# A change to a kernel

A Trainium2 kernel in raw Bass. Each change is traced through the code before it is run; then its result is given, and at the end why.

## The inputs

From the reference program:

~~~python
kernel_name = 'mk_dlrm_tower_d1_rec_r8_b8f143'
~~~

The reference program's inputs, by name, type and shape:

~~~text
dense_ctx: float32 [2048, 16]
ids: int32 [2048, 39]
tbl_0: float32 [1000, 32]
tbl_1: float32 [125000, 32]
tbl_2: float32 [12500, 32]
tbl_3: float32 [12500, 32]
tbl_4: float32 [1000, 32]
tbl_5: float32 [1250, 32]
tbl_6: float32 [1000, 32]
tbl_7: float32 [1000, 32]
tbl_8: float32 [12500, 32]
tbl_9: float32 [1000, 32]
tbl_10: float32 [1000, 32]
tbl_11: float32 [1000, 32]
tbl_12: float32 [1250, 32]
tbl_13: float32 [125000, 32]
tbl_14: float32 [1000, 32]
tbl_15: float32 [1000, 32]
tbl_16: float32 [125000, 32]
tbl_17: float32 [1250, 32]
tbl_18: float32 [125000, 32]
tbl_19: float32 [1250, 32]
tbl_20: float32 [1250, 32]
tbl_21: float32 [125000, 32]
tbl_22: float32 [125000, 32]
tbl_23: float32 [12500, 32]
tbl_24: float32 [1000, 32]
tbl_25: float32 [12500, 32]
tbl_26: float32 [1000, 32]
tbl_27: float32 [125000, 32]
tbl_28: float32 [1250, 32]
tbl_29: float32 [1000, 32]
tbl_30: float32 [1000, 32]
tbl_31: float32 [1000, 32]
tbl_32: float32 [1250, 32]
tbl_33: float32 [1000, 32]
tbl_34: float32 [1250, 32]
tbl_35: float32 [1250, 32]
tbl_36: float32 [1250, 32]
tbl_37: float32 [1000, 32]
tbl_38: float32 [12500, 32]
W_top1: float32 [757, 512]
b_top1: float32 [512]
W_top2: float32 [512, 256]
b_top2: float32 [256]
W_top3: float32 [256, 1]
L0_rec_w: float32 [32, 741, 32]
~~~

## The kernel

This version passes the check below.

~~~python
import numpy as np
import concourse.bass as bass
from concourse import mybir
from contextlib import ExitStack
P = 128
F = 39
D = 32
B = 2048
NB = 512
NT = B // NB
TPG = NB // P
C = P // D
NG = -(-F // C)
DENSE = 16
H1, H2 = 512, 256
PAIRS = F * (F - 1) // 2
def fields_in(g):
    return min(C, F - C * g)
def plan():
    units, steps, first_step = [], [], []
    for g in range(NG):
        first_step.append(len(steps))
        start = len(units)
        for gi in range(g + 1):
            js = range(C * g, C * g + fields_in(g))
            for j in js if gi < g else reversed(js):
                if C * gi < j:
                    units.append((g, gi, j))
        for u in range(start, len(units), 2):
            steps.append(list(range(u, min(u + 2, len(units)))))
    first_step.append(len(steps))
    return units, steps, first_step
UNITS, STEPS, FIRST_STEP = plan()
NU, NS = len(UNITS), len(STEPS)
STEP_OF = {u: n for n, us in enumerate(STEPS) for u in us}
UPT = P // C
NZ = -(-(PAIRS + DENSE) // P)
def place_sums():
    free = [(t, v % 4, C * (v // 4)) for t in range(NZ) for v in range(UPT)
            if not (t == NZ - 1 and v % 4 == 0 and C * (v // 4) < DENSE)]
    places, behind_two, behind_three = [], None, None
    for g, gi, j in UNITS:
        n = min(C, j - C * gi)
        if n == 1 and behind_three:
            place, behind_three = behind_three, None
        elif n == 2 and behind_two and behind_two[0] == free[0][0]:
            place, behind_two = behind_two, None
        else:
            place = free.pop(0)
            tile, quad, row = place
            if n == 2:
                behind_two = (tile, quad, row + 2)
            if n == 3 or (n == 2 and fields_in(g) < C):
                behind_three = (tile, quad, row + 3)
                behind_two = behind_two if n == 3 else None
        places.append(place)
    return places
PLACES = place_sums()
WP = 8
NP = NU // WP
SELW = 2 * D - 1
R = 5
assert NU % WP == 0 and NG % R == 0 and NG % 2 == 0
LEAD = 9
SPLIT_LAG = 0
def bring(steps_ahead, chunks_ahead):
    places = {}
    for g in range(2, NG):
        places.setdefault(max(FIRST_STEP[max(g - chunks_ahead, 1)], FIRST_STEP[g] - steps_ahead), []).append(g)
    return places
BRING_FIRST = bring(8, 1)
BRING = bring(LEAD, 2)
def at(t, per_group, n):
    return per_group * t + n
MLP = ([(1, m, k) for m in range(H1 // P) for k in range(NZ)]
       + [(2, m, k) for m in range(H2 // P) for k in range(H1 // P)]
       + [(3, 0, k) for k in range(H2 // P)])
LAYER_INPUTS = {1: NZ, 2: H1 // P, 3: H2 // P}
ITEM = {(1, m): m for m in range(H1 // P)} | {(2, m): H1 // P + m for m in range(H2 // P)} | {(3, 0): H1 // P + H2 // P}
NI = len(ITEM)
def mlp_pieces(batch):
    done = batch * 3 // 2
    return MLP[done:(batch + 1) * 3 // 2]
def last_step_with(gi):
    return max(STEP_OF[u] for u in range(NU) if UNITS[u][1] == gi)
def last_step_of_tile(tile):
    return max(STEP_OF[u] for u in range(NU) if PLACES[u][0] == tile)
def pieces_for(g):
    def needed(x):
        return -(-(STEPS[FIRST_STEP[x + 1] - 1][-1] + 1) // WP) if x >= 0 else 0
    return range(needed(g - 1), needed(g))
def tower(nc, tables, ids, dense, w, w1, b1, w2, b2, w3, sel_in, ident_in, y):
    F32, F32R, I32 = mybir.dt.float32, mybir.dt.float32r, mybir.dt.int32
    ALU, ACT = mybir.AluOpType, mybir.ActivationFunctionType
    IDX_A = 5 * C
    with ExitStack() as ctx:
        def sb(name, shape, dt=F32):
            return ctx.enter_context(nc.sbuf_tensor(name, shape, dt))
        def sem(name):
            return ctx.enter_context(nc.semaphore(name))
        w4 = sb("w4", [P, NU, P], F32R)
        e_rows = sb("e_rows", [P, R, TPG, P])
        eT = sb("eT", [P, NG, NB])
        parts = sb("parts", [P, 2, 2, NB], F32R)
        e4 = sb("e4", [P, 2, C, NB], F32R)
        prod = sb("prod", [P, 4, 2, NB])
        zT = sb("zT", [P, NZ, NB])
        h1 = sb("h1", [P, H1 // P, NB])
        w1s = sb("w1s", [P, NZ, H1])
        w2s = sb("w2s", [P, H1 // P, H2])
        w3s = sb("w3s", [P, H2 // P])
        b1s = sb("b1s", [P, H1 // P])
        b2s = sb("b2s", [P, H2 // P])
        sel = sb("sel", [P, SELW])
        ident = sb("ident", [P, P])
        dense_g = sb("dense_g", [P, TPG, DENSE])
        idx_a = sb("idx_a", [P, IDX_A * TPG], I32)
        idx_b = sb("idx_b", [P, (F - IDX_A) * TPG], I32)
        stage = h1[:, :, :].rearrange("p m n -> p (m n)").rearrange("p (s n) -> p s n", s=2)
        h2 = zT[:, NZ - H2 // P:NZ, :]
        y_sb = h1[0:1, 0, :]
        scratch = nc.dram_tensor("scratch", (2, C, 2, D, NB), F32, kind="Internal").ap()
        u_ps = ctx.enter_context(nc.psum_tensor("u_ps", [P, 2, 2, NB], F32))
        z_ps = ctx.enter_context(nc.psum_tensor("z_ps", [P, 2, NB], F32))
        t_ps = ctx.enter_context(nc.psum_tensor("t_ps", [P, NB], F32))
        m_ps = ctx.enter_context(nc.psum_tensor("m_ps", [P, NB], F32))
        s_const = sem("s_const")
        s_mlpw = sem("s_mlpw")
        s_idxa = sem("s_idxa")
        s_idxb = sem("s_idxb")
        s_dense = sem("s_dense")
        s_rows = [sem(f"s_rows{r}") for r in range(R)]
        s_tp = sem("s_tp")
        s_eh = sem("s_eh")
        s_et = sem("s_et")
        s_el = sem("s_el")
        s_scr = sem("s_scr")
        s_e4 = [sem("s_e40"), sem("s_e41")]
        s_stage = [sem("s_stage0"), sem("s_stage1")]
        s_wh = sem("s_wh")
        s_wl = sem("s_wl")
        s_held = sem("s_held")
        s_pad = sem("s_pad")
        s_u = sem("s_u")
        s_mul = sem("s_mul")
        s_red = sem("s_red")
        s_z = sem("s_z")
        s_zc = sem("s_zc")
        s_m = sem("s_m")
        s_mc = sem("s_mc")
        s_y = sem("s_y")
        ROWS = 16 * TPG
        E4 = 16 * 2
        E4_GROUP = E4 * NG // 2
        def rows_count(g):
            return ROWS * sum(fields_in(x) for x in range(g % R, g + 1, R))
        def rows_group(g):
            return rows_count(NG - R + g % R)
        def e4_count(g):
            return E4 * (g // 2 + 1)
        def hold(eng):
            eng.sem_inc(s_held, 1)
        block = ctx.enter_context(nc.Block())
        @block.gpsimd
        def _(pool):
            def group(t, first):
                for g in range(NG):
                    if g == 0:
                        pool.wait_ge(s_idxa, at(t, 16, 16))
                        hold(pool)
                    if C * g == IDX_A:
                        pool.wait_ge(s_idxb, at(t, 16, 16))
                        hold(pool)
                    if not first or g >= R:
                        pool.wait_ge(s_tp, at(t, NG, g - R + 1))
                        hold(pool)
                    for q in range(fields_in(g)):
                        f = C * g + q
                        idx, col = (idx_a, f * TPG) if f < IDX_A else (idx_b, (f - IDX_A) * TPG)
                        for n in range(TPG):
                            pool.indirect_dma_start(
                                e_rows[:, g % R, n, D * q:D * q + D], None, tables[f],
                                bass.IndirectOffsetOnAxis(ap=idx[:, col + n:col + n + 1], axis=0),
                            ).then_inc(s_rows[g % R], 16)
            group(0, True)
            with pool.Fori(1, NT) as t:
                group(t, False)
        @block.sync
        def _(sp):
            def load_piece(k):
                if k >= NP:
                    return
                if k >= 2:
                    sp.wait_ge(s_wl, k - 1)
                for r in range(4):
                    sp.dma_start(stage[D * r:D * r + D, k % 2, :],
                                 w[:, k * WP * P:(k + 1) * WP * P]).then_inc(s_stage[k % 2], 16)
            def stack_chunk(t, g, first):
                nj = fields_in(g)
                here = scratch[g % 2, 0:nj]
                if not first or g >= 2:
                    sp.wait_ge(s_e4[g % 2], at(t, E4_GROUP, e4_count(g) - E4))
                    hold(sp)
                sp.wait_ge(s_eh, at(t, NG, g + 1))
                hold(sp)
                sp.dma_start(here[:, 0], parts[0:D * nj, g % 2, 0, :].bitcast(F32)).then_inc(s_scr, 16)
                sp.wait_ge(s_el, at(t, NG, g + 1))
                hold(sp)
                sp.dma_start(here[:, 1], parts[0:D * nj, g % 2, 1, :].bitcast(F32)).then_inc(s_scr, 16)
                if not first or g >= 2:
                    sp.wait_ge(s_u, at(t, NS, FIRST_STEP[g - 1] if g >= 2 else FIRST_STEP[NG - 1 + g] - NS))
                    hold(sp)
                sp.wait_ge(s_scr, at(t, 32 * NG, 32 * (g + 1)))
                hold(sp)
                for r in range(2):
                    sp.dma_start(e4[2 * D * r:2 * D * (r + 1), g % 2, 0:nj, :].bitcast(F32),
                                 here.rearrange("j h a n -> (h a) j n")).then_inc(s_e4[g % 2], 16)
            def group(t, first):
                if not first:
                    sp.wait_ge(s_z, at(t, 1, 0))
                    hold(sp)
                    sp.wait_ge(s_tp, at(t, NG, 0))
                    hold(sp)
                dense_rows = dense[0:1] if first else dense[bass.ds(t, 1)]
                idx_rows = ids[0:1] if first else ids[bass.ds(t, 1)]
                next_rows = ids[1:2] if first else ids[bass.ds(t + 1, 1)]
                sp.dma_start(idx_b[:, :], idx_rows[:, :, IDX_A * TPG:].rearrange("t p n -> p (t n)")).then_inc(s_idxb, 16)
                sp.dma_start(dense_g[:, :, :], dense_rows.rearrange("t p n d -> p (t n) d")).then_inc(s_dense, 16)
                for g in range(NG):
                    if first:
                        for k in pieces_for(g):
                            load_piece(k + 2)
                    stack_chunk(t, g, first)
                    if C * (g + 1) == IDX_A:
                        sp.dma_start(idx_a[:, :], next_rows[:, :, 0:IDX_A * TPG].rearrange("t p n -> p (t n)")).then_inc(s_idxa, 16)
            sp.dma_start(idx_a[:, :], ids[0, :, 0:IDX_A * TPG]).then_inc(s_idxa, 16)
            sp.dma_start(ident[:, :], ident_in).then_inc(s_const, 16)
            load_piece(0)
            sp.dma_start(sel[:, :], sel_in).then_inc(s_const, 16)
            load_piece(1)
            group(0, True)
            with sp.Fori(1, NT) as t:
                group(t, False)
            sp.wait_ge(s_idxa, 16 * (NT + 1))
        @block.tensor
        def _(pe):
            def transpose_chunk(t, g, first):
                pe.wait_ge(s_rows[g % R], at(t, rows_group(g), rows_count(g)))
                if not first or g >= 1:
                    pe.wait_ge(s_et, at(t, NG, g))
                n = D * fields_in(g)
                for b in range(TPG):
                    last = nc.tensor.transpose(t_ps[0:n, b * P:b * P + P], e_rows[:, g % R, b, 0:n], ident[:, :])
                last.then_inc(s_tp, 1)
            def interact(t, n, first):
                g = UNITS[STEPS[n][0]][0]
                if n in FIRST_STEP:
                    pe.wait_ge(s_e4[g % 2], at(t, E4_GROUP, e4_count(g)))
                    if first:
                        pe.wait_ge(s_wl, max(pieces_for(g), default=0) + 1)
                if n >= 2:
                    pe.wait_ge(s_mul, at(t, NS, n - 1))
                for i, u in enumerate(STEPS[n]):
                    last = nc.tensor.matmul(u_ps[:, n % 2, i, :], w4[:, u, :], e4[:, g % 2, UNITS[u][2] - C * g, :],
                                            start=True, stop=True)
                last.then_inc(s_u, 1)
            def reduce(t, batch, first):
                pe.wait_ge(s_mul, at(t, NS, batch[-1] + 1))
                for n in batch:
                    for i, u in enumerate(STEPS[n]):
                        tile, quad, row = PLACES[u]
                        opens = (tile, quad) not in [x[:2] for x in PLACES[:u]]
                        closes = (tile, quad) not in [x[:2] for x in PLACES[u + 1:]] and (tile, quad) != (NZ - 1, 0)
                        if tile >= 2 and tile not in [x[0] for x in PLACES[:u]]:
                            pe.wait_ge(s_zc, at(t, NZ, tile - 1))
                        last = nc.tensor.matmul(z_ps[D * quad:D * quad + D, tile % 2, :],
                                                sel[:, D - 1 - row:2 * D - 1 - row], prod[:, n % 4, i, :],
                                                start=opens, stop=closes, skip_group_check=True)
                    last.then_inc(s_red, 1)
            def add_dense(t):
                pe.wait_ge(s_dense, at(t, 16, 16))
                for b in range(TPG):
                    last = nc.tensor.matmul(z_ps[0:DENSE, (NZ - 1) % 2, b * P:b * P + P], dense_g[:, b, :],
                                            ident[:, :], start=False, stop=b == TPG - 1, skip_group_check=True)
                last.then_inc(s_z, 1)
            def mlp_piece(t, layer, m, k):
                if (layer, m, k) == (1, 0, 0):
                    pe.wait_ge(s_mlpw, 16 * 5)
                    pe.wait_ge(s_zc, at(t, NZ, NZ))
                elif k == 0:
                    pe.wait_ge(s_mc, at(t, NI, ITEM[layer, m]))
                stop = k == LAYER_INPUTS[layer] - 1
                if layer == 1:
                    last = nc.tensor.matmul(m_ps[:, :], w1s[:, k, m * P:m * P + P], zT[:, k, :], start=k == 0, stop=stop)
                elif layer == 2:
                    last = nc.tensor.matmul(m_ps[:, :], w2s[:, k, m * P:m * P + P], h1[:, k, :], start=k == 0, stop=stop)
                else:
                    last = nc.tensor.matmul(m_ps[0:1, :], w3s[:, k:k + 1], h2[:, k, :], start=k == 0, stop=stop)
                if stop:
                    last.then_inc(s_m, 1)
            def group(t, first):
                transpose_chunk(t, 0, first)
                transpose_chunk(t, 1, first)
                for n in range(0, NS + 2, 2):
                    for x in range(n, min(n + 2, NS)):
                        for g in (BRING_FIRST if first else BRING).get(x, ()):
                            transpose_chunk(t, g, first)
                        interact(t, x, first)
                    if not first:
                        for piece in mlp_pieces(n // 2):
                            mlp_piece(t - 1, *piece)
                    if n >= 2:
                        reduce(t, range(n - 2, min(n, NS)), first)
                add_dense(t)
            pe.wait_ge(s_const, 32)
            group(0, True)
            with pe.Fori(1, NT) as t:
                group(t, False)
            for piece in MLP:
                mlp_piece(NT - 1, *piece)
        @block.scalar
        def _(act):
            def take_chunk(t, g, first):
                n = D * fields_in(g)
                if not first or g >= 2:
                    act.wait_ge(s_scr, at(t, 32 * NG, 32 * (g - 1)))
                act.wait_ge(s_tp, at(t, NG, g + 1))
                nc.scalar.copy(parts[0:n, g % 2, 0, :], t_ps[0:n, :]).then_inc(s_eh, 1)
                if not first:
                    act.wait_ge(s_mul, at(t, NS, last_step_with(g) + 1 - NS))
                nc.scalar.copy(eT[0:n, g, :], t_ps[0:n, :]).then_inc(s_et, 1)
            def weights_high(k):
                act.wait_ge(s_stage[k % 2], 64 * (k // 2 + 1))
                nc.scalar.copy(w4[:, k * WP:(k + 1) * WP, :].rearrange("p u n -> p (u n)"),
                               stage[:, k % 2, :]).then_inc(s_wh, 1)
            def take_z(t, tile, first):
                if tile < NZ - 1:
                    act.wait_ge(s_red, at(t, NS, last_step_of_tile(tile) + 1))
                else:
                    act.wait_ge(s_z, at(t, 1, 1))
                if not first and tile == 0:
                    act.wait_ge(s_m, at(t - 1, NI, H1 // P))
                nc.scalar.copy(zT[:, tile, :], z_ps[:, tile % 2, :]).then_inc(s_zc, 1)
            def take_mlp(t, layer, m, dst):
                act.wait_ge(s_m, at(t, NI, ITEM[layer, m] + 1))
                if layer == 1:
                    nc.scalar.activation(h1[:, m, :], m_ps[:, :], ACT.Relu, bias=b1s[:, m:m + 1]).then_inc(s_mc, 1)
                elif layer == 2:
                    nc.scalar.activation(h2[:, m, :], m_ps[:, :], ACT.Relu, bias=b2s[:, m:m + 1]).then_inc(s_mc, 1)
                else:
                    nc.scalar.copy(y_sb, m_ps[0:1, :]).then_inc(s_mc, 1)
                    act.wait_ge(s_mc, at(t, NI, NI))
                    act.sem_inc(s_held, 1)
                    act.dma_start(dst, y_sb).then_inc(s_y, 16)
            def group(t, first):
                if first:
                    for k in pieces_for(0):
                        weights_high(k)
                take_chunk(t, 0, first)
                if first:
                    for k in pieces_for(1):
                        weights_high(k)
                take_chunk(t, 1, first)
                for n in range(0, NS + 2, 2):
                    for x in (n, n + 1):
                        for g in (BRING_FIRST if first else BRING).get(x, ()):
                            if first:
                                for k in pieces_for(g):
                                    weights_high(k)
                            take_chunk(t, g, first)
                    if not first:
                        for layer, m, k in mlp_pieces(n // 2):
                            if k == LAYER_INPUTS[layer] - 1:
                                take_mlp(t - 1, layer, m, y[bass.ds(t - 1, 1), :])
                    for tile in range(NZ - 1):
                        if last_step_of_tile(tile) in (n - 2, n - 1):
                            take_z(t, tile, first)
                take_z(t, NZ - 1, first)
                if not first:
                    act.wait_ge(s_y, at(t, 16, 0))
            for dst, src in ((w1s[:, :, :], w1), (w2s[:, :, :], w2), (w3s[:, :], w3), (b1s[:, :], b1), (b2s[:, :], b2)):
                act.dma_start(dst, src).then_inc(s_mlpw, 16)
            group(0, True)
            act.wait_ge(s_mlpw, 16 * 5)
            with act.Fori(1, NT) as t:
                group(t, False)
            for layer, m in ITEM:
                take_mlp(NT - 1, layer, m, y[NT - 1:NT, :])
            act.wait_ge(s_y, 16 * NT)
        @block.vector
        def _(dve):
            def split_chunk(t, g, first):
                n = D * fields_in(g)
                dve.wait_ge(s_et, at(t, NG, g + 1))
                nc.vector.tensor_tensor(parts[0:n, g % 2, 1, :], eT[0:n, g, :], parts[0:n, g % 2, 0, :].bitcast(F32),
                                        ALU.subtract).then_inc(s_el, 1)
            def weights_low(k):
                dve.wait_ge(s_wh, k + 1)
                piece = w4[P // 2:P, k * WP:(k + 1) * WP, :].rearrange("p u n -> p (u n)")
                nc.vector.tensor_tensor(piece, stage[P // 2:P, k % 2, :], piece.bitcast(F32),
                                        ALU.subtract).then_inc(s_wl, 1)
            def multiply(t, n, first):
                dve.wait_ge(s_u, at(t, NS, n + 1))
                if n >= 4:
                    dve.wait_ge(s_red, at(t, NS, n - 3))
                elif n == 0 and not first:
                    dve.wait_ge(s_red, at(t, NS, 0))
                k = len(STEPS[n])
                gi = [UNITS[u][1] for u in STEPS[n]]
                e = eT[:, gi[0]:gi[-1] + 1, :]
                if k == 2 and gi[0] == gi[1]:
                    e = e.broadcast_to([P, 2, NB])
                nc.vector.tensor_tensor(prod[:, n % 4, 0:k, :], u_ps[:, n % 2, 0:k, :], e,
                                        ALU.mult).then_inc(s_mul, 1)
            def group(t, first):
                for g in (0, 1):
                    if first:
                        for k in pieces_for(g):
                            weights_low(k)
                    split_chunk(t, g, first)
                for n in range(NS):
                    for g in (BRING_FIRST if first else BRING).get(n - SPLIT_LAG, ()):
                        if first:
                            for k in pieces_for(g):
                                weights_low(k)
                        split_chunk(t, g, first)
                    multiply(t, n, first)
            nc.vector.memset(eT[D * fields_in(NG - 1):P, NG - 1, :], 0.0).then_inc(s_pad, 1)
            dve.wait_ge(s_pad, 1)
            group(0, True)
            with dve.Fori(1, NT) as t:
                group(t, False)
def kernel(**inputs):
    import numpy as _np
    import concourse.bacc as _bacc
    from concourse import mybir as _mybir
    from concourse.bass_utils import run_bass_kernel_spmd as _run
    nc = _bacc.Bacc("TRN2", target_bir_lowering=False, num_devices=1)
    arrays = {}
    def give(name, a):
        a = _np.ascontiguousarray(a)
        arrays[f"in_{name}_dram"] = a
        return nc.dram_tensor(f"in_{name}_dram", a.shape, _mybir.dt.from_np(a.dtype), kind="ExternalInput").ap()
    tables = [give(f"tbl_{f}", inputs[f"tbl_{f}"]) for f in range(F)]
    ids = _np.asarray(inputs["ids"])
    by_group = ids.reshape(NT, TPG, P, F).transpose(0, 2, 3, 1).reshape(NT, P, F * TPG)
    ids_in = give("ids", _np.concatenate([by_group, _np.zeros_like(by_group[:1])]))
    dense = _np.asarray(inputs["dense_ctx"]).reshape(NT, TPG, P, DENSE).transpose(0, 2, 1, 3)
    dense_in = give("dense", dense)
    w = _np.asarray(inputs["L0_rec_w"])
    w1 = _np.asarray(inputs["W_top1"])
    w_units = _np.zeros((D, NU, C, D), w.dtype)
    w1_rows = _np.zeros((NZ * P, H1), w1.dtype)
    for u, (g, gi, j) in enumerate(UNITS):
        tile, quad, row = PLACES[u]
        for q in range(min(C, j - C * gi)):
            i = C * gi + q
            pair = i * F - i * (i + 1) // 2 + j - i - 1
            w_units[:, u, q, :] = w[:, pair, :]
            w1_rows[tile * P + D * quad + row + q] = w1[pair]
    w1_rows[(NZ - 1) * P:(NZ - 1) * P + DENSE] = w1[PAIRS:]
    w_in = give("w", w_units.reshape(D, NU * P))
    w1_in = give("w1", w1_rows.reshape(NZ, P, H1).transpose(1, 0, 2))
    w2_in = give("w2", _np.asarray(inputs["W_top2"]).reshape(H1 // P, P, H2).transpose(1, 0, 2))
    w3_in = give("w3", _np.asarray(inputs["W_top3"]).reshape(H2 // P, P).T)
    b1_in = give("b1", _np.asarray(inputs["b_top1"]).reshape(H1 // P, P).T)
    b2_in = give("b2", _np.asarray(inputs["b_top2"]).reshape(H2 // P, P).T)
    sel = _np.zeros((P, SELW), _np.float32)
    for p in range(P):
        sel[p, D - 1 + p // D] = 1.0
    sel_in = give("sel", sel)
    ident_in = give("ident", _np.eye(P, dtype=_np.float32))
    y = nc.dram_tensor("out_y_dram", (NT, NB), _mybir.dt.float32, kind="ExternalOutput").ap()
    tower(nc, tables, ids_in, dense_in, w_in, w1_in, b1_in, w2_in, b2_in, w3_in, sel_in, ident_in, y)
    r = _run(nc, [arrays], core_ids=[0])
    return r.results[0]["out_y_dram"].reshape(B, 1)
~~~

## The check

Each version is built for the chip and then run in the instruction-level simulator with its race detector on. The run must end, and the outputs must be finite and agree with the reference within bounds. A version can fail by a data race, a semaphore race, a deadlock, NaN or inf, wrong values, a read of memory that it has not written, or a refusal by the build. The simulator fills memory that was never written with NaN and refuses most reads of bytes that still belong to an earlier tile.

## Change 1, to the kernel above

~~~diff
--- before.py
+++ after.py
@@ -61,15 +61,13 @@
 SELW = 2 * D - 1
 R = 5
 assert NU % WP == 0 and NG % R == 0 and NG % 2 == 0
-LEAD = 9
+SMALL = 3
+PER_TWO = 3
+STEPS_BEFORE = 8
 SPLIT_LAG = 0
-def bring(steps_ahead, chunks_ahead):
-    places = {}
-    for g in range(2, NG):
-        places.setdefault(max(FIRST_STEP[max(g - chunks_ahead, 1)], FIRST_STEP[g] - steps_ahead), []).append(g)
-    return places
-BRING_FIRST = bring(8, 1)
-BRING = bring(LEAD, 2)
+BRING = {}
+for g in range(2, NG):
+    BRING.setdefault(FIRST_STEP[g - 1] + (0 if g - 1 <= SMALL else STEPS_BEFORE), []).append(g)
 def at(t, per_group, n):
     return per_group * t + n
 MLP = ([(1, m, k) for m in range(H1 // P) for k in range(NZ)]
@@ -79,16 +77,19 @@
 ITEM = {(1, m): m for m in range(H1 // P)} | {(2, m): H1 // P + m for m in range(H2 // P)} | {(3, 0): H1 // P + H2 // P}
 NI = len(ITEM)
 def mlp_pieces(batch):
-    done = batch * 3 // 2
-    return MLP[done:(batch + 1) * 3 // 2]
+    return MLP[batch * PER_TWO // 2:(batch + 1) * PER_TWO // 2]
+Z_FREE = next(b for b in range(NS) if (1, H1 // P - 1, NZ - 1) in mlp_pieces(b))
 def last_step_with(gi):
     return max(STEP_OF[u] for u in range(NU) if UNITS[u][1] == gi)
 def last_step_of_tile(tile):
     return max(STEP_OF[u] for u in range(NU) if PLACES[u][0] == tile)
-def pieces_for(g):
-    def needed(x):
-        return -(-(STEPS[FIRST_STEP[x + 1] - 1][-1] + 1) // WP) if x >= 0 else 0
-    return range(needed(g - 1), needed(g))
+def pieces_with(g):
+    def until(x):
+        return min(NP, 2 + 3 * x) if x >= 0 else 0
+    assert g + 1 == NG or WP * until(g) > STEPS[FIRST_STEP[g + 2] - 1][-1]
+    return range(until(g - 1), until(g))
+def pieces_until(g):
+    return pieces_with(g - 1).stop if g else 1
 def tower(nc, tables, ids, dense, w, w1, b1, w2, b2, w3, sel_in, ident_in, y):
     F32, F32R, I32 = mybir.dt.float32, mybir.dt.float32r, mybir.dt.int32
     ALU, ACT = mybir.AluOpType, mybir.ActivationFunctionType
@@ -227,10 +228,10 @@
                 sp.dma_start(idx_b[:, :], idx_rows[:, :, IDX_A * TPG:].rearrange("t p n -> p (t n)")).then_inc(s_idxb, 16)
                 sp.dma_start(dense_g[:, :, :], dense_rows.rearrange("t p n d -> p (t n) d")).then_inc(s_dense, 16)
                 for g in range(NG):
+                    stack_chunk(t, g, first)
                     if first:
-                        for k in pieces_for(g):
+                        for k in pieces_with(g):
                             load_piece(k + 2)
-                    stack_chunk(t, g, first)
                     if C * (g + 1) == IDX_A:
                         sp.dma_start(idx_a[:, :], next_rows[:, :, 0:IDX_A * TPG].rearrange("t p n -> p (t n)")).then_inc(s_idxa, 16)
             sp.dma_start(idx_a[:, :], ids[0, :, 0:IDX_A * TPG]).then_inc(s_idxa, 16)
@@ -257,7 +258,7 @@
                 if n in FIRST_STEP:
                     pe.wait_ge(s_e4[g % 2], at(t, E4_GROUP, e4_count(g)))
                     if first:
-                        pe.wait_ge(s_wl, max(pieces_for(g), default=0) + 1)
+                        pe.wait_ge(s_wl, pieces_until(g))
                 if n >= 2:
                     pe.wait_ge(s_mul, at(t, NS, n - 1))
                 for i, u in enumerate(STEPS[n]):
@@ -303,7 +304,7 @@
                 transpose_chunk(t, 1, first)
                 for n in range(0, NS + 2, 2):
                     for x in range(n, min(n + 2, NS)):
-                        for g in (BRING_FIRST if first else BRING).get(x, ()):
+                        for g in BRING.get(x, ()):
                             transpose_chunk(t, g, first)
                         interact(t, x, first)
                     if not first:
@@ -353,27 +354,24 @@
                     act.sem_inc(s_held, 1)
                     act.dma_start(dst, y_sb).then_inc(s_y, 16)
             def group(t, first):
-                if first:
-                    for k in pieces_for(0):
-                        weights_high(k)
-                take_chunk(t, 0, first)
-                if first:
-                    for k in pieces_for(1):
-                        weights_high(k)
-                take_chunk(t, 1, first)
+                for g in (0, 1):
+                    take_chunk(t, g, first)
+                    if first:
+                        for k in pieces_with(g):
+                            weights_high(k)
                 for n in range(0, NS + 2, 2):
                     for x in (n, n + 1):
-                        for g in (BRING_FIRST if first else BRING).get(x, ()):
+                        for g in BRING.get(x, ()):
+                            take_chunk(t, g, first)
                             if first:
-                                for k in pieces_for(g):
+                                for k in pieces_with(g):
                                     weights_high(k)
-                            take_chunk(t, g, first)
                     if not first:
                         for layer, m, k in mlp_pieces(n // 2):
                             if k == LAYER_INPUTS[layer] - 1:
                                 take_mlp(t - 1, layer, m, y[bass.ds(t - 1, 1), :])
                     for tile in range(NZ - 1):
-                        if last_step_of_tile(tile) in (n - 2, n - 1):
+                        if max(last_step_of_tile(tile) // 2 + 1, Z_FREE) == n // 2:
                             take_z(t, tile, first)
                 take_z(t, NZ - 1, first)
                 if not first:
@@ -414,16 +412,16 @@
                                         ALU.mult).then_inc(s_mul, 1)
             def group(t, first):
                 for g in (0, 1):
+                    split_chunk(t, g, first)
                     if first:
-                        for k in pieces_for(g):
+                        for k in pieces_with(g):
                             weights_low(k)
-                    split_chunk(t, g, first)
                 for n in range(NS):
-                    for g in (BRING_FIRST if first else BRING).get(n - SPLIT_LAG, ()):
+                    for g in BRING.get(n - SPLIT_LAG, ()):
+                        split_chunk(t, g, first)
                         if first:
-                            for k in pieces_for(g):
+                            for k in pieces_with(g):
                                 weights_low(k)
-                        split_chunk(t, g, first)
                     multiply(t, n, first)
             nc.vector.memset(eT[D * fields_in(NG - 1):P, NG - 1, :], 0.0).then_inc(s_pad, 1)
             dve.wait_ge(s_pad, 1)
~~~

### Trace

1. Diff hunks in order.
   - Constants: `LEAD`, `bring`, `BRING_FIRST` go. One `BRING` replaces both, with `SMALL`, `PER_TWO`, `STEPS_BEFORE`.
   - `mlp_pieces` is rewritten and `Z_FREE` is new. `pieces_for` becomes `pieces_with` and `pieces_until`.
   - sync: `stack_chunk` now precedes `load_piece(k + 2)`, touching stage, s_stage, s_wl, s_scr, s_e4.
   - tensor: the s_wl threshold becomes `pieces_until(g)`, and transposes follow the new `BRING`.
   - scalar: `take_chunk` comes before `weights_high`, and `take_z` moves to `max(last//2+1, Z_FREE)`, touching z_ps, zT, s_zc.
   - vector: `split_chunk` comes before `weights_low`.

2. Numbers. NG=10. Chunk g has 4g+3 units (29 for g=9), so NU=200 and NP=25. FIRST_STEP = 0,2,6,12,20,30,42,56,72,90,105, so NS=105. PAIRS+DENSE=757, so NZ=6. The new `BRING` puts chunk 2 at step 2, 3 at 6, 4 at 12, 5 at 28, 6 at 38, 7 at 50, 8 at 64, 9 at 80. Each lies at or after FIRST_STEP[g-1] and before FIRST_STEP[g].

3. Names. Every use of `BRING_FIRST` (tensor, scalar, vector) and of `pieces_for` (sync, tensor, scalar, vector) is replaced. `Z_FREE` is evaluated after `mlp_pieces`, `MLP` and `NS` exist. The module-level `g` is shadowed by locals and parameters.

4. Does the assert in `pieces_with` fire? until(x)=2+3x capped at 25: 2,5,8,11,14,17,20,23,25,25. The test compares 8·until(g) with the last unit of chunk g+1: 16>9, 40>20, 64>35, 88>54, 112>77, 136>104, 160>135, 184>170, 200>199. All hold, and g=9 is excused by `g + 1 == NG`. FIRST_STEP[10] exists for g=8.

5. Does the PE read w4 before it is written? Chunk 0 waits s_wl≥1 (units 0..7, needs 0..2). Chunk 1 waits until(0)=2 (units to 15, needs up to 9). Chunk 5 waits until(4)=14 (to 111, needs 77). Chunk 9 waits until(8)=25, everything. The range of piece 25 onward is empty for g=9 but that `.stop` is never consulted. The chain high, s_wh, low, s_wl covers both halves of w4, since `weights_low` waits `s_wh, k + 1`.

6. Stage slots. `load_piece(k)` waits `s_wl, k - 1`, so piece k-2 has been read by ACT and DVE before its slot is overwritten. `weights_high` waits 64·(k//2+1) on its own slot's semaphore, and pieces k and k+2 never fly together because of that same s_wl wait. So no wait is met by foreign increments. Pieces 0,1 are loaded up front and k+2 for k=0..24 gives 2..24 with 25,26 returned early. Each is loaded once, in order.

7. Can the new order deadlock in the first group? First trips:
   - ACT: chunk 0, high 0,1, chunk 1, high 2,3,4, then at batch n=2 chunk 2, high 5,6,7.
   - DVE: split 0, low 0,1, split 1, low 2,3,4, multiply 0,1, split 2, low 5,6,7.
   - SP: stack 0, load 2 (s_wl≥1), load 3 (≥2), stack 1, loads 4,5,6 (≥3,4,5), stack 2, loads 7,8,9 (≥6,7,8).
   
   Stack 0 needs eh 1 and el 1, both ahead of the pieces. High 2,3 need loads 2,3, which need low 0,1, already issued. High 4 needs load 4, behind stack 1, which needs split 1; DVE runs split 1 before low 2. It moves.

8. Middle trip. Pieces of chunk g are until(g-1)..until(g)-1. The first two are already loaded by the loop after stack g-1; the third waits for stack g. Stack g needs el g+1, given by the split just before, and s_u≥FIRST_STEP[g-1]. DVE splits g only at a step ≥FIRST_STEP[g-1], so the multiplies of all earlier steps have been issued and therefore the PE finished those steps. For g=5 at step 28: s_u≥20 is met, load 16 follows, s_wl reaches 17. No cycle. Last: chunk 9 has no pieces; chunk 8 at step 64 has 23,24, both loaded after stack 7.

9. PE transposes: chunk g waits s_et≥g, which ACT gives for chunk g-1 in an earlier batch (chunk 1 before the loop). All `BRING` keys are even, so ACT's batch n takes a chunk that the PE transposes at the start of the same batch. `parts` is guarded by `s_scr` 32·(g-1), stack g-2, whose inputs are all earlier.

10. `take_z` delay. `mlp_pieces` keeps batch·3//2. Piece (1,3,5) is MLP index 23, and batch 15 covers 22,23, so Z_FREE=15. Places used: chunks 0..3 take 2+5+10+13=30, so tile 0 ends with chunk 4's first two units, step 20. Its old batch was 11, now 15. Tile 1 takes 14+2 from chunk 4 and 16 from chunk 5, ending at unit 70, step 37, batch 19. Tile 2 first appears at step 38, whose reduce sits in PE batch 20.
    
    Does the PE block on `s_zc` for tile 2 before ACT can supply it? ACT gives tile 0 in batch 15. Everything ACT needs up to there is chunk 5 (PE step 28), s_red≥21 (PE batch 11) and, for t≥1, s_m of four items (PE batch 15). All precede PE batch 20. The later tiles keep their old batch, as 19 and up exceed 15, and the order of tiles 0..4 is still ascending, so the s_zc counts mean what they meant.

11. zT overwrite: tile 0 waits `s_m, at(t - 1, NI, H1 // P)`, so all layer 1 readers are done. h2 is zT tiles 4,5; the layer 3 pieces end at MLP index 33, batch 22, and ACT takes that item before it writes tile 4, far later. z_ps: tile 0's bank stays untouched while tile 1 uses the other, closed by the tile≥2 wait. The PE writing tile 2 into tile 0's bank waits for the copy, so no bank collision.

12. Steady group: mlp results are taken in the batch that issues their last piece, after the chunk. The PE's `s_mc` waits look at earlier items only. eT rewrite keeps its `s_mul` wait, and multiply of gi=g comes after split g in DVE order. h1 over stage: group 1's activations follow s_m, after the PE passed s_wl≥25.

13. idx_a reload still follows stack 4, which implies s_tp≥5 and thus the gathers of fields 0..19 are done. No buffer grows.

14. Weighing: no ordering was removed. The riskiest new access is the PE's w4 read under the looser threshold, closed by `pe.wait_ge(s_wl, pieces_until(g))` together with the assert. The riskiest new wait position is tile 0's `take_z`, closed by batch 15 against 20. The forecast is that the version passes.

Verdict before the run: it passes the check (chance of passing: 93 in 100).

### Result

The version passed the check.

## Why change 1 passed

A near version deadlocked:

~~~text
DeadlockException: Deadlock detected!
simulate(): machine quiescent with 7 timeline(s) still parked — deadlock:
  Core 0: PE waits for SP, SP waits for ACT, ACT waits for PE.
  The program has branches, so an instruction said to be still to come may never run.
  Core 0: PE is stuck at I-2538 (RegisterAlu, just before kernel.py:264): s_e41 (Sem116) is 224 and must be >= 256. SP I-1385 (DMACopy, kernel.py:216) adds 16 on each pass of its loop, and SP is stuck in that loop at I-1463; 9 more instructions would add to it.
[cut]
~~~

From that version to this one:

~~~diff
--- before.py
+++ after.py
@@ -63,4 +63,5 @@
 assert NU % WP == 0 and NG % R == 0 and NG % 2 == 0
 SMALL = 3
+PER_TWO = 3
 STEPS_BEFORE = 8
 SPLIT_LAG = 0
@@ -77,6 +78,6 @@
 NI = len(ITEM)
 def mlp_pieces(batch):
-    done = batch * 3 // 2
-    return MLP[done:(batch + 1) * 3 // 2]
+    return MLP[batch * PER_TWO // 2:(batch + 1) * PER_TWO // 2]
+Z_FREE = next(b for b in range(NS) if (1, H1 // P - 1, NZ - 1) in mlp_pieces(b))
 def last_step_with(gi):
     return max(STEP_OF[u] for u in range(NU) if UNITS[u][1] == gi)
@@ -371,5 +372,5 @@
                                 take_mlp(t - 1, layer, m, y[bass.ds(t - 1, 1), :])
                     for tile in range(NZ - 1):
-                        if last_step_of_tile(tile) in (n - 2, n - 1):
+                        if max(last_step_of_tile(tile) // 2 + 1, Z_FREE) == n // 2:
                             take_z(t, tile, first)
                 take_z(t, NZ - 1, first)
~~~

The tightest point is tile 0's `take_z` in each looped group. Before writing `zT` it runs `act.wait_ge(s_m, at(t - 1, NI, H1 // P))`. The PE grants that only after piece (1,3,5), `MLP` index 23, in batch 15. In that batch the PE first runs step 30, which waits for chunk 5 in `e4`.

ACT takes chunk 5 at step 28, batch 14. `max(last_step_of_tile(tile) // 2 + 1, Z_FREE) == n // 2` moves tile 0 from batch 11 to 15, after that chunk.

The near version used `last_step_of_tile(tile) in (n - 2, n - 1)`. ACT would stop in batch 11 with chunk 5 untaken, SP would lack `s_eh` for it, and the PE would never reach piece (1,3,5). The message fits: at t = 1 chunk 5 needs 160 + 96 = 256 on `s_e41`, and 224 is the count after chunk 3. It names the three-engine cycle; that ACT is parked on `s_m` is deduced from the code, since that part is cut.

The original kernel had the early `take_z` too, but `bring(LEAD, 2)` put chunk 5 at step 21, batch 10, and chunk 6 at step 33, batch 16, either side of the wait. The deciding rule comes from the code: an in-order engine must not wait for a result whose producer first needs that engine's later work.

On a chip. No chip run of this version is shown, and a pass in the simulator leaves that open.

The trace in hindsight. The forecast was right. One phrase is false: step 14 calls the PE's `s_wl` threshold looser. `pieces_until(g)` gives 1, 2, 5, 8, 11, 14, 17, 20, 23, 25, where the old expression gave 1, 2, 3, 5, 7, 10, 14, 17, 22, 25, so it is never lower and the `w4` read is no less guarded. Step 10 decided it: Z_FREE = 15, tile 0 ending at step 20 with old batch 11, and chunk 5 at PE step 28 all recount correctly. It tested the delay only against the PE's `s_zc` need in batch 20. It never stated the opposite edge, that the PE's step 30 needs ACT's chunk 5 before piece (1,3,5), so the reason for `Z_FREE` was missed. Step 14's "closed by batch 15 against 20" closes only the upper side; batch 14 against 15 closes the lower. The pass settles steps 7 and 8 on weight-piece progress in the simulator.

To carry over. When a change moves the step at which an in-order engine takes an input chunk, list that engine's waits now standing before it, and check that each one's producer can reach its increment without that chunk. Bound a moved wait from both sides: the latest its consumer allows and the earliest its producer allows.
